# A change to a kernel

A Trainium2 kernel in raw Bass. Each change is traced through the code before it is run; then its result is given, and at the end why.

## The inputs

From the reference program:

~~~python
kernel_name = 'mk_dlrm_tower_d1_rec_r8_5bc315'
~~~

The reference program's inputs, by name, type and shape:

~~~text
r_dense_features: float32 [512, 128]
ids: int32 [512, 26]
tbl_0: float32 [12500, 128]
tbl_1: float32 [1000, 128]
tbl_2: float32 [1250, 128]
tbl_3: float32 [12500, 128]
tbl_4: float32 [125000, 128]
tbl_5: float32 [1250, 128]
tbl_6: float32 [12500, 128]
tbl_7: float32 [12500, 128]
tbl_8: float32 [1250, 128]
tbl_9: float32 [1000, 128]
tbl_10: float32 [1000, 128]
tbl_11: float32 [1000, 128]
tbl_12: float32 [1250, 128]
tbl_13: float32 [1250, 128]
tbl_14: float32 [1250, 128]
tbl_15: float32 [1000, 128]
tbl_16: float32 [1250, 128]
tbl_17: float32 [12500, 128]
tbl_18: float32 [1250, 128]
tbl_19: float32 [1250, 128]
tbl_20: float32 [1250, 128]
tbl_21: float32 [1000, 128]
tbl_22: float32 [1000, 128]
tbl_23: float32 [1250, 128]
tbl_24: float32 [1250, 128]
tbl_25: float32 [1000, 128]
W_top1: float32 [607, 512]
b_top1: float32 [512]
W_top2: float32 [512, 256]
b_top2: float32 [256]
W_top3: float32 [256, 1]
~~~

## The kernel

This version passes the check below.

~~~python
import concourse.bass as bass
from concourse import mybir
from contextlib import ExitStack
F32 = mybir.dt.float32
F32R = mybir.dt.float32r
I32 = mybir.dt.int32
ACT = mybir.ActivationFunctionType
ALU = mybir.AluOpType
P = 128
B = 512
TILES = B // P
ROWS = [12500, 1000, 1250, 12500, 125000, 1250, 12500, 12500, 1250, 1000, 1000, 1000, 1250,
        1250, 1250, 1000, 1250, 12500, 1250, 1250, 1250, 1000, 1000, 1250, 1250, 1000]
NTAB = len(ROWS)
NF = NTAB + 1
SLOTS = 32
ONE_HOT = [1, 9, 10, 11, 15, 21, 22]
GATHERED = [f for f in range(NTAB) if f not in ONE_HOT]
KP = 125
CHUNKS = [ROWS[f] // KP for f in ONE_HOT]
MAXC = max(CHUNKS)
CHUNK0 = [sum(CHUNKS[:i]) for i in range(len(ONE_HOT) + 1)]
NOH, NG = len(ONE_HOT), len(GATHERED)
SLOT_FEATURE = [0] + [f + 1 for f in GATHERED] + [f + 1 for f in ONE_HOT]
GROUP = 4
GROUPS = [list(range(a, min(a + GROUP, NG))) for a in range(0, NG, GROUP)]
NGR = len(GROUPS)
NG_COL = NF - 1
QUADS = P // 32
Q = P // QUADS
CHUNK_Q = 8
NCH = Q // CHUNK_Q
BLOCKS = [(0, 4), (4, 4), (8, 4), (12, 4), (16, 4), (20, 2), (22, 2), (24, 1), (25, 1)]
BLOCK_OFF = [sum(n * (NF - 1 - g) for g, n in BLOCKS[:i]) for i in range(len(BLOCKS) + 1)]
NPAIR = BLOCK_OFF[-1] + 1
KT = NPAIR // P
assert KT * P == NPAIR
BANKS2 = [[0], [1], [2], [3], [4], [5, 6], [7, 8]]
NB2 = len(BANKS2)
HALVES, HB, HQ = 2, B // 2, 2 * Q
H1, H2 = 512, 256
N1, N2 = H1 // P, H2 // P
K1 = KT + 1
OH_RING, IDS_RING = 8, 4
WARM_UP = 9
def pair_rows_of_w1():
    rows = []
    for g0, n in BLOCKS:
        for g in range(g0, g0 + n):
            for f in range(g0 + 1, NF):
                if f <= g:
                    rows.append(None)
                    continue
                i, j = sorted((SLOT_FEATURE[g], SLOT_FEATURE[f]))
                rows.append(P + i * NF - i * (i + 1) // 2 + (j - i - 1))
    return rows
ACT_CHUNK = [(i, c) for i in range(NOH) for c in (3, 7)]
DVE_CHUNK = [(i, c) for i in range(NOH) for c in range(CHUNKS[i]) if (i, c) not in ACT_CHUNK]
def chunks_made(chunks, i):
    return len([k for k in chunks if k[0] <= i])
PIECES = [[(0, 4), (4, CHUNKS[0])]] + [[(0, c)] for c in CHUNKS[1:]]
def pieces_split(i, c=None):
    return sum(len(p) for p in PIECES[:i]) + len([p for p in PIECES[i] if c is None or p[0] <= c])
ALL_GROUPS = [(t, g) for t in range(TILES) for g in range(NGR)]
FIRST_TABLE = 1
EARLY = ALL_GROUPS[:NOH - FIRST_TABLE]
REST = {t: [(t, g) for g in range(NGR) if (t, g) not in EARLY] for t in range(TILES)}
BESIDE_GRAM = {0: REST[1][:NCH], 1: [None, REST[2][0], None, REST[2][1]],
               2: [None, REST[3][0], None, REST[3][1]], 3: []}
AFTER_PAIRS, AFTER_TURN, AFTER_LAYER1 = REST[2][2:3], REST[2][3:4], REST[2][4:]
AFTER_LAYER2, AFTER_LAYER3, LAST_GROUPS = REST[3][2:3], REST[3][3:4], REST[3][4:]
BEFORE_GRAM = {0: REST[0], 1: REST[1][NCH:], 2: AFTER_LAYER1, 3: LAST_GROUPS}
def gram_groups(t):
    return [("group", *k) for k in BEFORE_GRAM[t] + BESIDE_GRAM[t] if k]
def turn_fills(h):
    return [("turn", h, k) for k in range(KT)]
LOOK_ORDER = [("dense",)] + [("group", *k) for k in EARLY] + gram_groups(0) + gram_groups(1)
LOOK_ORDER += [("group", *k) for k in AFTER_PAIRS] + turn_fills(0) + [("group", *k) for k in AFTER_TURN]
LOOK_ORDER += gram_groups(2) + [("layer2", 0, n) for n in range(N2)]
LOOK_ORDER += [("group", *k) for k in AFTER_LAYER2 + AFTER_LAYER3]
LOOK_ORDER += gram_groups(3) + turn_fills(1) + [("layer2", 1, n) for n in range(N2)]
LOOK = {what: n for n, what in enumerate(LOOK_ORDER)}
assert FIRST_TABLE == 1 and all(("group", *k) in LOOK for k in ALL_GROUPS)
def look_on_act(what):
    return what[0] == "layer2" or (what[0] == "group" and what[2] % 2 == 1)
LOOK_ACT = [w for w in LOOK_ORDER if look_on_act(w)]
LOOK_DVE = [w for w in LOOK_ORDER if not look_on_act(w)]
LATE_ORDER = [("table", i) for i in range(NOH)]
for _h in range(HALVES):
    LATE_ORDER += [("layer1", _h, 0), ("layer1", _h, 1), ("layer3", _h)]
LATE = {what: n for n, what in enumerate(LATE_ORDER)}
def late_on_act(what):
    return what[0] == "table"
LATE_ACT = [w for w in LATE_ORDER if late_on_act(w)]
LATE_DVE = [w for w in LATE_ORDER if not late_on_act(w)]
PAIR_BANKS = 4
PAIR_NEED = [max(k for k in range(NB2) if BLOCK_OFF[BANKS2[k][0]] < (kt + 1) * P) for kt in range(KT)]
ROWS_OUT = 3 * 32 + NF
def build(nc, dense, ids_rows, ids_bcast, tables, w1, w2, b2, w3, out):
    with ExitStack() as ctx:
        def sb(name, shape, dt=F32):
            return ctx.enter_context(nc.sbuf_tensor(name, shape, dt))
        def sem(name):
            return ctx.enter_context(nc.semaphore(name))
        idx = sb("idx", [P, TILES, NTAB], I32)
        ids = sb("ids", [P, IDS_RING, B], I32)
        row0 = {c: sb(f"row_of_partition_{c}", [P, c]) for c in sorted(set(CHUNKS))}
        x_rows = sb("x_rows", [P, TILES, P])
        e_rows = sb("e_rows", [P, 2, NG, P])
        table = sb("table", [P, 2, MAXC, P])
        table_hi = sb("table_hi", [P, 2, MAXC, P], F32R)
        table_lo = sb("table_lo", [P, 2, MAXC, P], F32R)
        onehot = sb("onehot", [P, OH_RING, B], F32R)
        distance = sb("distance", [P, 2, B])
        eT = sb("eT", [P, B, SLOTS])
        x_hi = sb("x_hi", [P, B], F32R)
        x_lo = sb("x_lo", [P, B], F32R)
        dots = sb("dots", [P, NG_COL, HQ])
        pair_rows = sb("pair_rows", [HQ, QUADS, NPAIR])
        pT_hi = sb("pT_hi", [P, KT, HB], F32R)
        pT_lo = sb("pT_lo", [P, KT, HB], F32R)
        w1_raw = sb("w1_raw", [P, K1 + 1, H1])
        w1_hi = sb("w1_hi", [P, K1, H1], F32R)
        w1_lo = sb("w1_lo", [P, K1, H1], F32R)
        w2_raw = sb("w2_raw", [P, N1, H2])
        w2_hi = sb("w2_hi", [P, N1, H2], F32R)
        w2_lo = sb("w2_lo", [P, N1, H2], F32R)
        w3_sb = sb("w3_sb", [P, N2])
        b2_sb = sb("b2_sb", [P, N2])
        h1_hi = onehot[:, 0:2, :].rearrange("p a (k b) -> p (a k) b", b=HB)
        h1_lo = onehot[:, 2:4, :].rearrange("p a (k b) -> p (a k) b", b=HB)
        h2 = sb("h2", [P, N2, HB])
        y = sb("y", [1, B])
        ident = sb("ident", [P, P])
        one_col = sb("one_col", [P, P])
        look = ctx.enter_context(nc.psum_tensor("look", [P, 2, B], F32))
        gram = ctx.enter_context(nc.psum_tensor("gram", [P, 2, CHUNK_Q, P], F32))
        late = ctx.enter_context(nc.psum_tensor("late", [P, 2, B], F32))
        idx_in = sem("idx_in")
        ids_in = [sem(f"ids_in{k}") for k in range(IDS_RING)]
        table0_in = [sem(f"table0_in{k}") for k in range(2)]
        table_in = [sem(f"table_in{k}") for k in range(2)]
        x_in = sem("x_in")
        w_in = sem("w_in")
        rows_in = [[sem(f"rows_in{t}_{g}") for g in range(NGR)] for t in range(TILES)]
        y_out = sem("y_out")
        ident_ready = sem("ident_ready")
        row0_ready = sem("row0_ready")
        pads_ready = sem("pads_ready")
        bias_one = sem("bias_one")
        hi_ready = sem("hi_ready")
        lo_ready = sem("lo_ready")
        distance_ready = sem("distance_ready")
        pair_full = sem("pair_full")
        pair_act = sem("pair_act")
        pair_dve = sem("pair_dve")
        onehot_act = sem("onehot_act")
        onehot_dve = sem("onehot_dve")
        onehot_used = sem("onehot_used")
        look_full = sem("look_full")
        look_act = sem("look_act")
        look_dve = sem("look_dve")
        x_hi_ready = sem("x_hi_ready")
        w_sum = sem("w_sum")
        w_hi = sem("w_hi")
        w_lo = sem("w_lo")
        gram_full = sem("gram_full")
        dots_act = sem("dots_act")
        dots_dve = sem("dots_dve")
        late_full = sem("late_full")
        late_act = sem("late_act")
        late_dve = sem("late_dve")
        pT_hi_ready = sem("pT_hi_ready")
        h1_hi_ready = sem("h1_hi_ready")
        block = ctx.enter_context(nc.Block())
        def wait_look_done(eng, what):
            if look_on_act(what):
                eng.wait_ge(look_act, LOOK_ACT.index(what) + 1)
            else:
                eng.wait_ge(look_dve, LOOK_DVE.index(what) + 1)
        def wait_look_full(eng, what):
            eng.wait_ge(look_full, LOOK[what] + 1)
        def wait_late_done(eng, what):
            if late_on_act(what):
                eng.wait_ge(late_act, LATE_ACT.index(what) + 1)
            else:
                eng.wait_ge(late_dve, LATE_DVE.index(what) + 1)
        def wait_pairs_done(eng, h, k):
            fills = h * NB2 + k + 1
            odd = h * (NB2 // 2) + (k + 1) // 2
            eng.wait_ge(pair_act, fills - odd)
            if odd:
                eng.wait_ge(pair_dve, odd)
        def wait_late_full(eng, what):
            eng.wait_ge(late_full, LATE[what] + 1)
        def wait_onehot_free(eng, free):
            if free < 0:
                return
            k = max(a for a in range(NOH) if CHUNK0[a] <= free)
            if free == CHUNK0[k + 1] - 1:
                wait_late_full(eng, ("table", k))
            else:
                eng.wait_ge(onehot_used, free + 1 - k)
        @block.sync
        def _(sp):
            def load_table(i):
                c = CHUNKS[i]
                if i >= 2:
                    sp.wait_ge(lo_ready, pieces_split(i - 2))
                sp.dma_start(table[0:KP, i % 2, 0:c, :],
                             tables[ONE_HOT[i]].rearrange("(p c) d -> p c d", c=c)).then_inc(table_in[i % 2], 16)
            def load_ids(i):
                if i >= IDS_RING:
                    sp.wait_ge(onehot_dve, chunks_made(DVE_CHUNK, i - IDS_RING))
                    sp.wait_ge(onehot_act, chunks_made(ACT_CHUNK, i - IDS_RING))
                sp.dma_start(ids[:, i % IDS_RING, :], ids_bcast[ONE_HOT[i]:ONE_HOT[i] + 1, :].to_broadcast([P, B])
                             ).then_inc(ids_in[i % IDS_RING], 16)
            for k, (a, c) in enumerate(PIECES[0]):
                sp.dma_start(table[0:KP, 0, a:c, :], tables[ONE_HOT[0]].rearrange(
                    "(p c) d -> p c d", c=CHUNKS[0])[:, a:c, :]).then_inc(table0_in[k], 16)
            load_ids(1)
            load_table(1)
            sp.dma_start(x_rows[:, :, :], dense.rearrange("(t p) d -> p t d", p=P)).then_inc(x_in, 16)
            load_ids(2)
            load_ids(3)
            for i in range(2, NOH):
                load_table(i)
                if i + 2 < NOH:
                    load_ids(i + 2)
                if i == NOH - 1:
                    sp.dma_start(w1_raw[:, :, :], w1).then_inc(w_in, 16)
                    sp.dma_start(w2_raw[:, :, :], w2).then_inc(w_in, 16)
                    sp.dma_start(b2_sb[:, :], b2).then_inc(w_in, 16)
                    sp.dma_start(w3_sb[:, :], w3).then_inc(w_in, 16)
            wait_late_done(sp, ("layer3", HALVES - 1))
            sp.dma_start(out, y[:, :]).then_inc(y_out, 16)
            sp.wait_ge(y_out, 16)
        @block.gpsimd
        def _(pool):
            for c in sorted(row0):
                pool.iota(row0[c][:, :], pattern=[[1, c]], base=0, channel_multiplier=c,
                          allow_small_or_imprecise_dtypes=True).then_inc(row0_ready, 1)
            pool.memset(one_col[:, :], 1.0).then_inc(ident_ready, 1)
            pool.wait_ge(ident_ready, 1)
            pool.affine_select(out=ident[:, :], in_=one_col[:, :], compare_op=ALU.is_equal, fill=0.0,
                               base=0, pattern=[[-1, P]], channel_multiplier=1).then_inc(ident_ready, 1)
            pool.memset(pair_rows[:, :, NPAIR - 1:NPAIR], 1.0).then_inc(bias_one, 1)
            pool.wait_ge(idx_in, 16)
            for t, g in ALL_GROUPS:
                if t >= 2:
                    wait_look_full(pool, ("group", t - 2, g))
                for s in GROUPS[g]:
                    f = GATHERED[s]
                    pool.indirect_dma_start(
                        out=e_rows[:, t % 2, s, :], out_offset=None, in_=tables[f][:, :],
                        in_offset=bass.IndirectOffsetOnAxis(ap=idx[:, t, f:f + 1], axis=0)
                    ).then_inc(rows_in[t][g], 16)
        def pair_bank(k):
            bank = k % PAIR_BANKS
            return gram[:, bank // 2, bank % 2 * 4:bank % 2 * 4 + 4, :]
        eT_flat = eT[:, :, :].rearrange("d b s -> d (b s)")
        @block.tensor
        def _(pe):
            def look_bank(what):
                n = LOOK[what]
                if n >= 2:
                    wait_look_done(pe, LOOK_ORDER[n - 2])
                return look[:, n % 2, :]
            def late_bank(what):
                n = LATE[what]
                if n >= 2:
                    wait_late_done(pe, LATE_ORDER[n - 2])
                return late[:, n % 2, :]
            def turn_dense():
                pe.wait_ge(ident_ready, 2)
                pe.wait_ge(x_in, 16)
                bank = look_bank(("dense",))
                for t in range(TILES):
                    last = pe.transpose(bank[:, t * P:(t + 1) * P], x_rows[:, t, :], ident[:, :])
                last.then_inc(look_full, 1)
            def one_hot_product(i):
                bank = late_bank(("table", i))
                for c in range(CHUNKS[i]):
                    if c in [a for a, _ in PIECES[i]]:
                        pe.wait_ge(hi_ready, pieces_split(i, c))
                        pe.wait_ge(lo_ready, pieces_split(i, c))
                    if (i, c) in ACT_CHUNK:
                        pe.wait_ge(onehot_act, ACT_CHUNK.index((i, c)) + 1)
                    else:
                        pe.wait_ge(onehot_dve, DVE_CHUNK.index((i, c)) + 1)
                    hot = onehot[0:KP, (CHUNK0[i] + c) % OH_RING, :]
                    pe.matmul(bank, table_hi[0:KP, i % 2, c, :], hot, start=c == 0, stop=False)
                    last = pe.matmul(bank, table_lo[0:KP, i % 2, c, :], hot, start=False, stop=c == CHUNKS[i] - 1)
                    if c < CHUNKS[i] - 1:
                        last.then_inc(onehot_used, 1)
                last.then_inc(late_full, 1)
            def turn_group(t, g):
                bank = look_bank(("group", t, g))
                pe.wait_ge(rows_in[t][g], 16 * len(GROUPS[g]))
                for k, s in enumerate(GROUPS[g]):
                    last = pe.transpose(bank[:, k * P:(k + 1) * P], e_rows[:, t % 2, s, :], ident[:, :])
                last.then_inc(look_full, 1)
            def gram_tile(t):
                upto = LOOK["group", t, NGR - 1]
                if t == 0:
                    wait_late_done(pe, ("table", NOH - 1))
                    pe.wait_ge(pads_ready, 1)
                pe.wait_ge(look_act, len([w for w in LOOK_ACT if LOOK[w] <= upto]))
                pe.wait_ge(look_dve, len([w for w in LOOK_DVE if LOOK[w] <= upto]))
                if t == 2:
                    wait_pairs_done(pe, 0, NB2 - 1)
                for c in range(NCH):
                    n = t * NCH + c
                    if n >= 2:
                        pe.wait_ge(dots_act, n - 1)
                        pe.wait_ge(dots_dve, n - 1)
                    for q in range(CHUNK_Q):
                        b = t * P + (c * CHUNK_Q + q) * QUADS
                        last = pe.matmul(gram[0:ROWS_OUT, n % 2, q, 0:QUADS * NG_COL],
                                         eT_flat[:, b * SLOTS:b * SLOTS + ROWS_OUT],
                                         eT[:, b:b + QUADS, 0:NG_COL], start=True, stop=True)
                    last.then_inc(gram_full, 1)
                    if c < len(BESIDE_GRAM[t]) and BESIDE_GRAM[t][c]:
                        turn_group(*BESIDE_GRAM[t][c])
            def pairs_half(h):
                pe.wait_ge(dots_act, 2 * (h + 1) * NCH)
                pe.wait_ge(dots_dve, 2 * (h + 1) * NCH)
                for k, blocks in enumerate(BANKS2):
                    if k >= PAIR_BANKS:
                        wait_pairs_done(pe, h, k - PAIR_BANKS)
                    bank = pair_bank(k)
                    g0, g1 = BLOCKS[blocks[0]][0], sum(BLOCKS[blocks[-1]])
                    for g in range(g0, g1):
                        last = pe.transpose(bank[0:HQ, g - g0, 0:ROWS_OUT], dots[0:ROWS_OUT, g, :],
                                            ident[0:ROWS_OUT, 0:ROWS_OUT])
                    last.then_inc(pair_full, 1)
            def turn_pairs(h, k):
                bank = look_bank(("turn", h, k))
                pe.wait_ge(bias_one, 1)
                wait_pairs_done(pe, h, PAIR_NEED[k])
                for j in range(QUADS):
                    last = pe.transpose(bank[:, j * HQ:(j + 1) * HQ], pair_rows[:, j, k * P:(k + 1) * P],
                                        ident[0:HQ, 0:HQ])
                last.then_inc(look_full, 1)
            def layer1_tile(bank, n, k, hi, lo, first, last_one):
                o = bank[:, (n % 2) * HB:(n % 2 + 1) * HB]
                rows = slice(n * P, (n + 1) * P)
                pe.matmul(o, w1_hi[:, k, rows], hi, start=first, stop=False, skip_group_check=True)
                pe.matmul(o, w1_hi[:, k, rows], lo, start=False, stop=False, skip_group_check=True)
                return pe.matmul(o, w1_lo[:, k, rows], hi, start=False, stop=last_one, skip_group_check=True)
            def layer1_dense(h):
                if h == 0:
                    pe.wait_ge(w_hi, 1)
                    pe.wait_ge(w_lo, 1)
                cols = slice(h * HB, (h + 1) * HB)
                for i in range(2):
                    bank = late_bank(("layer1", h, i))
                    for n in (2 * i, 2 * i + 1):
                        layer1_tile(bank, n, KT, x_hi[:, cols], x_lo[:, cols], n % 2 == 0, False)
            def layer1_pairs(h):
                def step(i, k):
                    bank = late[:, LATE["layer1", h, i] % 2, :]
                    wait_look_done(pe, ("turn", h, k))
                    for n in (2 * i, 2 * i + 1):
                        last = layer1_tile(bank, n, k, pT_hi[:, k, :], pT_lo[:, k, :], False, k == KT - 1)
                    return last
                step(0, 0)
                step(1, 0)
                for i in range(2):
                    for k in range(1, KT):
                        last = step(i, k)
                    last.then_inc(late_full, 1)
            def layer2(h):
                if h == 0:
                    pe.wait_ge(w_hi, 2)
                    pe.wait_ge(w_lo, 2)
                banks = [look_bank(("layer2", h, n)) for n in range(N2)]
                def step(n, k):
                    o = banks[n][:, 0:HB]
                    rows = slice(n * P, (n + 1) * P)
                    pe.matmul(o, w2_hi[:, k, rows], h1_hi[:, k, :], start=k == 0, stop=False)
                    pe.matmul(o, w2_hi[:, k, rows], h1_lo[:, k, :], start=False, stop=False)
                    return pe.matmul(o, w2_lo[:, k, rows], h1_hi[:, k, :], start=False, stop=k == N1 - 1)
                wait_late_done(pe, ("layer1", h, 0))
                for n in range(N2):
                    for k in (0, 1):
                        step(n, k)
                wait_late_done(pe, ("layer1", h, 1))
                for n in range(N2):
                    for k in (2, 3):
                        last = step(n, k)
                    last.then_inc(look_full, 1)
            def layer3(h):
                bank = late_bank(("layer3", h))
                for k in range(N2):
                    wait_look_done(pe, ("layer2", h, k))
                    last = pe.matmul(bank[0:1, 0:HB], w3_sb[:, k:k + 1], h2[:, k, :], start=k == 0, stop=k == N2 - 1)
                last.then_inc(late_full, 1)
            def groups(ks):
                for k in ks:
                    turn_group(*k)
            pe.wait_ge(ident_ready, 2)
            for _ in range(WARM_UP):
                pe.matmul(gram[:, 0, 0, :], ident[:, :], ident[:, :], start=True, stop=True)
            for i in range(NOH):
                one_hot_product(i)
                if i >= FIRST_TABLE:
                    turn_group(*EARLY[i - FIRST_TABLE])
                else:
                    turn_dense()
            groups(BEFORE_GRAM[0])
            gram_tile(0)
            groups(BEFORE_GRAM[1])
            layer1_dense(0)
            gram_tile(1)
            pairs_half(0)
            groups(AFTER_PAIRS)
            for k in range(KT):
                turn_pairs(0, k)
            groups(AFTER_TURN)
            layer1_pairs(0)
            groups(BEFORE_GRAM[2])
            gram_tile(2)
            layer2(0)
            groups(AFTER_LAYER2)
            layer3(0)
            groups(AFTER_LAYER3)
            layer1_dense(1)
            groups(BEFORE_GRAM[3])
            gram_tile(3)
            pairs_half(1)
            for k in range(KT):
                turn_pairs(1, k)
            layer1_pairs(1)
            layer2(1)
            layer3(1)
        def group_copy(eng, copy, t, g, done):
            what = ("group", t, g)
            n = len(GROUPS[g])
            wait_look_full(eng, what)
            s = 1 + GROUPS[g][0]
            copy(eT[:, t * P:(t + 1) * P, s:s + n].rearrange("d b f -> d f b"),
                 look[:, LOOK[what] % 2, 0:n * P].rearrange("d (f b) -> d f b", f=n)).then_inc(done, 1)
        def dots_copy(copy, t, c, j):
            n = t * NCH + c
            rows = slice(32 * j, min(32 * j + 32, ROWS_OUT))
            q0 = (t % 2) * Q + c * CHUNK_Q
            return copy(dots[rows, :, q0:q0 + CHUNK_Q].rearrange("f g q -> f q g"),
                        gram[rows, n % 2, :, j * NG_COL:(j + 1) * NG_COL])
        def pair_copy(copy, k):
            first = BLOCKS[BANKS2[k][0]][0]
            for blk in BANKS2[k]:
                g0, ng = BLOCKS[blk]
                src = pair_bank(k)[0:HQ, g0 - first:g0 - first + ng, :].rearrange(
                    "q g (j f) -> q g j f", j=QUADS)[:, :, :, g0 + 1:NF]
                dst = pair_rows[:, :, BLOCK_OFF[blk]:BLOCK_OFF[blk + 1]].rearrange(
                    "q j (g w) -> q g j w", g=ng)
                last = copy(dst, src)
            return last
        def turned(h, k):
            src = look[:, LOOK["turn", h, k] % 2, 0:HB].rearrange("p (j q) -> p j q", j=QUADS)
            return [src] + [t[:, k, :].rearrange("p (q j) -> p j q", j=QUADS) for t in (pT_hi, pT_lo)]
        @block.scalar
        def _(act):
            def copy(dst, src):
                return act.activation(dst, src, ACT.Copy)
            def split_hi(i):
                if i >= 2:
                    wait_late_full(act, ("table", i - 2))
                for k, (a, c) in enumerate(PIECES[i]):
                    if i == 0:
                        act.wait_ge(table0_in[k], 16)
                    else:
                        act.wait_ge(table_in[i % 2], 16 * (i // 2 + i % 2))
                    copy(table_hi[0:KP, i % 2, a:c, :], table[0:KP, i % 2, a:c, :]).then_inc(hi_ready, 1)
            def one_hot(i, c):
                n = ACT_CHUNK.index((i, c))
                free = CHUNK0[i] + c - OH_RING
                act.activation(distance[0:KP, n % 2, :], ids[0:KP, i % IDS_RING, :], ACT.Abs,
                               bias=row0[CHUNKS[i]][0:KP, c:c + 1], scale=-1.0).then_inc(distance_ready, 1)
                wait_onehot_free(act, free)
                act.wait_ge(distance_ready, n + 1)
                act.activation(onehot[0:KP, (free + OH_RING) % OH_RING, :], distance[0:KP, n % 2, :], ACT.Relu,
                               bias=1.0, scale=-1.0).then_inc(onehot_act, 1)
            def table_copy(i):
                wait_late_full(act, ("table", i))
                copy(eT[:, :, 1 + NG + i], late[:, LATE["table", i] % 2, :]).then_inc(late_act, 1)
            act.dma_start(idx[:, :, :], ids_rows).then_inc(idx_in, 16)
            act.dma_start(ids[:, 0, :], ids_bcast[ONE_HOT[0]:ONE_HOT[0] + 1, :].to_broadcast([P, B])
                          ).then_inc(ids_in[0], 16)
            act.wait_ge(row0_ready, len(row0))
            split_hi(0)
            def groups(ks):
                for k in ks:
                    if look_on_act(("group", *k)):
                        group_copy(act, copy, *k, look_act)
            def one_hots(i, c):
                if i < NOH:
                    if c == ACT_CHUNK[0][1]:
                        act.wait_ge(ids_in[i % IDS_RING], 16 * (i // IDS_RING + 1))
                    one_hot(i, c)
            one_hots(0, 3)
            one_hots(0, 7)
            for i in range(NOH):
                if i + 1 < NOH:
                    split_hi(i + 1)
                if i:
                    one_hots(i, 7)
                one_hots(i + 1, 3)
                if i == 1:
                    wait_look_full(act, ("dense",))
                    bank = look[:, LOOK["dense",] % 2, :]
                    copy(eT[:, :, 0], bank)
                    copy(x_hi[:, :], bank).then_inc(x_hi_ready, 1)
                if i >= 1:
                    table_copy(i - 1)
                if i - 1 >= FIRST_TABLE:
                    groups([EARLY[i - 1 - FIRST_TABLE]])
            table_copy(NOH - 1)
            groups(EARLY[-1:])
            act.wait_ge(w_in, 16 * 4)
            act.wait_ge(w_sum, 1)
            copy(w1_hi[:, :, :], w1_raw[:, 0:K1, :]).then_inc(w_hi, 1)
            def dots_tile(t):
                if t == 2:
                    act.wait_ge(pair_full, NB2)
                for c in range(NCH):
                    act.wait_ge(gram_full, t * NCH + c + 1)
                    dots_copy(copy, t, c, 0)
                    dots_copy(copy, t, c, 1).then_inc(dots_act, 1)
                    groups([k for k in BESIDE_GRAM[t][c:c + 1] if k])
            def pairs_half(h):
                if h:
                    wait_look_full(act, ("turn", h - 1, KT - 1))
                for k in range(0, NB2, 2):
                    act.wait_ge(pair_full, h * NB2 + k + 1)
                    pair_copy(copy, k).then_inc(pair_act, 1)
            def turn_hi(h):
                if h:
                    wait_late_full(act, ("layer1", h - 1, 1))
                for k in range(KT):
                    wait_look_full(act, ("turn", h, k))
                    src, hi, _ = turned(h, k)
                    copy(hi, src).then_inc(pT_hi_ready, 1)
            def h1_split(h):
                if h:
                    wait_look_full(act, ("layer2", h - 1, N2 - 1))
                for i in range(2):
                    wait_late_full(act, ("layer1", h, i))
                    act.activation(h1_hi[:, 2 * i:2 * i + 2, :], late[:, LATE["layer1", h, i] % 2, :].rearrange(
                        "n (k b) -> n k b", k=2), ACT.Relu).then_inc(h1_hi_ready, 1)
            def h2_relu(h):
                if h:
                    wait_late_full(act, ("layer3", h - 1))
                for n in range(N2):
                    wait_look_full(act, ("layer2", h, n))
                    act.activation(h2[:, n, :], look[:, LOOK["layer2", h, n] % 2, 0:HB],
                                   ACT.Relu, bias=b2_sb[:, n:n + 1]).then_inc(look_act, 1)
            groups(BEFORE_GRAM[0])
            dots_tile(0)
            copy(w2_hi[:, :, :], w2_raw[:, :, :]).then_inc(w_hi, 1)
            groups(BEFORE_GRAM[1])
            dots_tile(1)
            pairs_half(0)
            groups(AFTER_PAIRS)
            turn_hi(0)
            groups(AFTER_TURN)
            h1_split(0)
            groups(BEFORE_GRAM[2])
            dots_tile(2)
            h2_relu(0)
            groups(AFTER_LAYER2 + AFTER_LAYER3 + BEFORE_GRAM[3])
            dots_tile(3)
            pairs_half(1)
            turn_hi(1)
            h1_split(1)
            h2_relu(1)
        @block.vector
        def _(dve):
            copy = dve.tensor_copy
            def split_lo(i):
                for a, c in PIECES[i]:
                    dve.wait_ge(hi_ready, pieces_split(i, a))
                    dve.tensor_tensor(table_lo[0:KP, i % 2, a:c, :], table[0:KP, i % 2, a:c, :],
                                      table_hi[0:KP, i % 2, a:c, :].bitcast(F32), ALU.subtract
                                      ).then_inc(lo_ready, 1)
            def one_hot(i, c):
                n = CHUNK0[i] + c
                wait_onehot_free(dve, n - OH_RING)
                dve.tensor_scalar(onehot[0:KP, n % OH_RING, :], ids[0:KP, i % IDS_RING, :],
                                  row0[CHUNKS[i]][0:KP, c:c + 1], None, ALU.is_equal).then_inc(onehot_dve, 1)
            dve.memset(eT[:, :, NF:SLOTS], 0.0).then_inc(pads_ready, 1)
            dve.wait_ge(row0_ready, len(row0))
            def groups(ks):
                for k in ks:
                    if not look_on_act(("group", *k)):
                        group_copy(dve, copy, *k, look_dve)
            def one_hots(i, mine):
                for c in mine:
                    one_hot(i, c)
            mine = [c for a, c in DVE_CHUNK if a == 0]
            dve.wait_ge(ids_in[0], 16)
            one_hots(0, mine[:2])
            split_lo(0)
            one_hots(0, mine[2:])
            for i in range(NOH):
                if i + 1 < NOH:
                    split_lo(i + 1)
                    dve.wait_ge(ids_in[(i + 1) % IDS_RING], 16 * ((i + 1) // IDS_RING + 1))
                    one_hots(i + 1, [c for a, c in DVE_CHUNK if a == i + 1])
                if i == 1:
                    dve.wait_ge(x_hi_ready, 1)
                    dve.tensor_tensor(x_lo[:, :], look[:, LOOK["dense",] % 2, :], x_hi[:, :].bitcast(F32),
                                      ALU.subtract).then_inc(look_dve, 1)
                if i - 1 >= FIRST_TABLE:
                    groups([EARLY[i - 1 - FIRST_TABLE]])
            dve.wait_ge(w_in, 16 * 4)
            dve.tensor_tensor(w1_raw[:, KT, :], w1_raw[:, KT, :], w1_raw[:, KT + 1, :], ALU.add
                              ).then_inc(w_sum, 1)
            groups(EARLY[-1:])
            def dots_tile(t):
                if t == 2:
                    dve.wait_ge(pair_full, NB2)
                for c in range(NCH):
                    dve.wait_ge(gram_full, t * NCH + c + 1)
                    dots_copy(copy, t, c, 2)
                    dots_copy(copy, t, c, 3).then_inc(dots_dve, 1)
                    groups([k for k in BESIDE_GRAM[t][c:c + 1] if k])
            def pairs_half(h):
                if h:
                    wait_look_full(dve, ("turn", h - 1, KT - 1))
                for k in range(1, NB2, 2):
                    dve.wait_ge(pair_full, h * NB2 + k + 1)
                    pair_copy(copy, k).then_inc(pair_dve, 1)
            def turn_lo(h):
                for k in range(KT):
                    dve.wait_ge(pT_hi_ready, KT * h + k + 1)
                    src, hi, lo = turned(h, k)
                    dve.tensor_tensor(lo, src, hi.bitcast(F32), ALU.subtract).then_inc(look_dve, 1)
            def h1_rest(h):
                for i in range(2):
                    dve.wait_ge(h1_hi_ready, 2 * h + i + 1)
                    rows = slice(2 * i, 2 * i + 2)
                    dve.scalar_tensor_tensor(out=h1_lo[:, rows, :],
                                             in0=late[:, LATE["layer1", h, i] % 2, :].rearrange(
                                                 "n (k b) -> n k b", k=2),
                                             scalar=0.0, in1=h1_hi[:, rows, :].bitcast(F32),
                                             op0=ALU.max, op1=ALU.subtract).then_inc(late_dve, 1)
            def y_copy(h):
                wait_late_full(dve, ("layer3", h))
                copy(y[0:1, h * HB:(h + 1) * HB], late[0:1, LATE["layer3", h] % 2, 0:HB]).then_inc(late_dve, 1)
            groups(BEFORE_GRAM[0])
            dve.wait_ge(w_hi, 1)
            dve.tensor_tensor(w1_lo[:, :, :], w1_raw[:, 0:K1, :], w1_hi[:, :, :].bitcast(F32), ALU.subtract
                              ).then_inc(w_lo, 1)
            dots_tile(0)
            groups(BEFORE_GRAM[1])
            dots_tile(1)
            dve.wait_ge(w_hi, 2)
            dve.tensor_tensor(w2_lo[:, :, :], w2_raw[:, :, :], w2_hi[:, :, :].bitcast(F32), ALU.subtract
                              ).then_inc(w_lo, 1)
            pairs_half(0)
            groups(AFTER_PAIRS)
            turn_lo(0)
            groups(AFTER_TURN)
            h1_rest(0)
            groups(BEFORE_GRAM[2])
            dots_tile(2)
            groups(AFTER_LAYER2)
            y_copy(0)
            groups(AFTER_LAYER3 + BEFORE_GRAM[3])
            dots_tile(3)
            pairs_half(1)
            turn_lo(1)
            h1_rest(1)
            y_copy(1)
def kernel(**inputs):
    import numpy as np
    import concourse.bacc as bacc
    from concourse.bass_utils import run_bass_kernel_spmd
    ids = np.ascontiguousarray(inputs["ids"])
    w1 = np.ascontiguousarray(inputs["W_top1"])
    npairs = NF * (NF - 1) // 2
    w1_rows = np.zeros((NPAIR + 2 * P, H1), w1.dtype)
    w1_rows[NPAIR - 1] = inputs["b_top1"]
    for n, r in enumerate(pair_rows_of_w1()):
        if r is not None:
            w1_rows[n] = w1[r]
    w1_rows[NPAIR:NPAIR + P] = w1[0:P]
    w1_rows[NPAIR + P:] = w1[P + npairs:]
    arrays = {
        "dense": np.ascontiguousarray(inputs["r_dense_features"]),
        "ids_rows": np.ascontiguousarray(ids.reshape(TILES, P, NTAB).transpose(1, 0, 2)),
        "ids_bcast": np.ascontiguousarray(ids.T),
        "w1": np.ascontiguousarray(w1_rows.reshape(K1 + 1, P, H1).transpose(1, 0, 2)),
        "w2": np.ascontiguousarray(np.asarray(inputs["W_top2"]).reshape(N1, P, H2).transpose(1, 0, 2)),
        "b2": np.ascontiguousarray(np.asarray(inputs["b_top2"]).reshape(N2, P).T),
        "w3": np.ascontiguousarray(np.asarray(inputs["W_top3"]).reshape(N2, P).T),
    }
    for f in range(NTAB):
        arrays[f"tbl_{f}"] = np.ascontiguousarray(inputs[f"tbl_{f}"])
    nc = bacc.Bacc("TRN2", target_bir_lowering=False, num_devices=1)
    ap = {name: nc.dram_tensor(f"in_{name}", a.shape, mybir.dt.from_np(a.dtype), kind="ExternalInput").ap()
          for name, a in arrays.items()}
    out = nc.dram_tensor("out_y", (1, B), F32, kind="ExternalOutput").ap()
    build(nc, ap["dense"], ap["ids_rows"], ap["ids_bcast"], [ap[f"tbl_{f}"] for f in range(NTAB)],
          ap["w1"], ap["w2"], ap["b2"], ap["w3"], out)
    r = run_bass_kernel_spmd(nc, [{f"in_{name}": a for name, a in arrays.items()}], core_ids=[0])
    return r.results[0]["out_y"].reshape(B, 1)
~~~

## The check

Each version is built for the chip and then run in the instruction-level simulator with its race detector on. The run must end, and the outputs must be finite and agree with the reference within bounds. A version can fail by a data race, a semaphore race, a deadlock, NaN or inf, wrong values, a read of memory that it has not written, or a refusal by the build. The simulator fills memory that was never written with NaN and refuses most reads of bytes that still belong to an earlier tile.

## Change 1, to the kernel above

~~~diff
--- before.py
+++ after.py
@@ -41,7 +41,10 @@
 H1, H2 = 512, 256
 N1, N2 = H1 // P, H2 // P
 K1 = KT + 1
-OH_RING, IDS_RING = 8, 4
+OH_RING, IDS_RING = 8, 2
+FOR_ACT, FOR_DVE = 0, 1
+SPLIT_P = 112
+IDS_AHEAD = 2
 WARM_UP = 9
 def pair_rows_of_w1():
     rows = []
@@ -96,14 +99,17 @@
 PAIR_BANKS = 4
 PAIR_NEED = [max(k for k in range(NB2) if BLOCK_OFF[BANKS2[k][0]] < (kt + 1) * P) for kt in range(KT)]
 ROWS_OUT = 3 * 32 + NF
-def build(nc, dense, ids_rows, ids_bcast, tables, w1, w2, b2, w3, out):
+def build(nc, dense, ids_rows, ids_hot, tables, w1, w2, b2, w3, out):
     with ExitStack() as ctx:
         def sb(name, shape, dt=F32):
             return ctx.enter_context(nc.sbuf_tensor(name, shape, dt))
         def sem(name):
             return ctx.enter_context(nc.semaphore(name))
         idx = sb("idx", [P, TILES, NTAB], I32)
-        ids = sb("ids", [P, IDS_RING, B], I32)
+        ids_in_sb = sb("ids_in_sb", [NOH, B], I32)
+        ids_f = sb("ids_f", [NOH, B], F32R)
+        pick_f = sb("pick_f", [NOH, NOH, P])
+        pick = sb("pick", [NOH, NOH, P], F32R)
         row0 = {c: sb(f"row_of_partition_{c}", [P, c]) for c in sorted(set(CHUNKS))}
         x_rows = sb("x_rows", [P, TILES, P])
         e_rows = sb("e_rows", [P, 2, NG, P])
@@ -137,7 +143,10 @@
         gram = ctx.enter_context(nc.psum_tensor("gram", [P, 2, CHUNK_Q, P], F32))
         late = ctx.enter_context(nc.psum_tensor("late", [P, 2, B], F32))
         idx_in = sem("idx_in")
-        ids_in = [sem(f"ids_in{k}") for k in range(IDS_RING)]
+        ids_in = sem("ids_in")
+        pick_ready = sem("pick_ready")
+        pick_rounded = sem("pick_rounded")
+        ids_full = sem("ids_full")
         table0_in = [sem(f"table0_in{k}") for k in range(2)]
         table_in = [sem(f"table_in{k}") for k in range(2)]
         x_in = sem("x_in")
@@ -207,26 +216,17 @@
                 c = CHUNKS[i]
                 if i >= 2:
                     sp.wait_ge(lo_ready, pieces_split(i - 2))
-                sp.dma_start(table[0:KP, i % 2, 0:c, :],
-                             tables[ONE_HOT[i]].rearrange("(p c) d -> p c d", c=c)).then_inc(table_in[i % 2], 16)
-            def load_ids(i):
-                if i >= IDS_RING:
-                    sp.wait_ge(onehot_dve, chunks_made(DVE_CHUNK, i - IDS_RING))
-                    sp.wait_ge(onehot_act, chunks_made(ACT_CHUNK, i - IDS_RING))
-                sp.dma_start(ids[:, i % IDS_RING, :], ids_bcast[ONE_HOT[i]:ONE_HOT[i] + 1, :].to_broadcast([P, B])
-                             ).then_inc(ids_in[i % IDS_RING], 16)
+                rows = tables[ONE_HOT[i]].rearrange("(p c) d -> p c d", c=c)
+                for lo, hi in ((0, SPLIT_P), (SPLIT_P, KP)):
+                    sp.dma_start(table[lo:hi, i % 2, 0:c, :], rows[lo:hi, :, :]).then_inc(table_in[i % 2], 16)
             for k, (a, c) in enumerate(PIECES[0]):
-                sp.dma_start(table[0:KP, 0, a:c, :], tables[ONE_HOT[0]].rearrange(
-                    "(p c) d -> p c d", c=CHUNKS[0])[:, a:c, :]).then_inc(table0_in[k], 16)
-            load_ids(1)
+                rows = tables[ONE_HOT[0]].rearrange("(p c) d -> p c d", c=CHUNKS[0])
+                for lo, hi in ((0, SPLIT_P), (SPLIT_P, KP)):
+                    sp.dma_start(table[lo:hi, 0, a:c, :], rows[lo:hi, a:c, :]).then_inc(table0_in[k], 16)
             load_table(1)
             sp.dma_start(x_rows[:, :, :], dense.rearrange("(t p) d -> p t d", p=P)).then_inc(x_in, 16)
-            load_ids(2)
-            load_ids(3)
             for i in range(2, NOH):
                 load_table(i)
-                if i + 2 < NOH:
-                    load_ids(i + 2)
                 if i == NOH - 1:
                     sp.dma_start(w1_raw[:, :, :], w1).then_inc(w_in, 16)
                     sp.dma_start(w2_raw[:, :, :], w2).then_inc(w_in, 16)
@@ -244,6 +244,10 @@
             pool.wait_ge(ident_ready, 1)
             pool.affine_select(out=ident[:, :], in_=one_col[:, :], compare_op=ALU.is_equal, fill=0.0,
                                base=0, pattern=[[-1, P]], channel_multiplier=1).then_inc(ident_ready, 1)
+            pool.memset(pick_f[:, :, :], 1.0).then_inc(pick_ready, 1)
+            pool.wait_ge(pick_ready, 1)
+            pool.affine_select(out=pick_f[:, :, :], in_=pick_f[:, :, :], compare_op=ALU.is_equal, fill=0.0,
+                               base=0, pattern=[[-1, NOH], [0, P]], channel_multiplier=1).then_inc(pick_ready, 1)
             pool.memset(pair_rows[:, :, NPAIR - 1:NPAIR], 1.0).then_inc(bias_one, 1)
             pool.wait_ge(idx_in, 16)
             for t, g in ALL_GROUPS:
@@ -258,6 +262,8 @@
         def pair_bank(k):
             bank = k % PAIR_BANKS
             return gram[:, bank // 2, bank % 2 * 4:bank % 2 * 4 + 4, :]
+        def ids_bank(i, eng):
+            return gram[:, eng, i % IDS_RING * 4:i % IDS_RING * 4 + 4, :].rearrange("p q c -> p (q c)")
         eT_flat = eT[:, :, :].rearrange("d b s -> d (b s)")
         @block.tensor
         def _(pe):
@@ -399,11 +405,20 @@
             def groups(ks):
                 for k in ks:
                     turn_group(*k)
+            def spread_ids(i):
+                for eng in (FOR_ACT, FOR_DVE):
+                    last = pe.matmul(ids_bank(i, eng), pick[:, i, :], ids_f[:, :], start=True, stop=True)
+                last.then_inc(ids_full, 1)
             pe.wait_ge(ident_ready, 2)
             for _ in range(WARM_UP):
                 pe.matmul(gram[:, 0, 0, :], ident[:, :], ident[:, :], start=True, stop=True)
+            pe.wait_ge(pick_rounded, 2)
+            for i in range(IDS_AHEAD):
+                spread_ids(i)
             for i in range(NOH):
                 one_hot_product(i)
+                if i + IDS_AHEAD < NOH:
+                    spread_ids(i + IDS_AHEAD)
                 if i >= FIRST_TABLE:
                     turn_group(*EARLY[i - FIRST_TABLE])
                 else:
@@ -469,14 +484,14 @@
                     wait_late_full(act, ("table", i - 2))
                 for k, (a, c) in enumerate(PIECES[i]):
                     if i == 0:
-                        act.wait_ge(table0_in[k], 16)
+                        act.wait_ge(table0_in[k], 16 * 2)
                     else:
-                        act.wait_ge(table_in[i % 2], 16 * (i // 2 + i % 2))
+                        act.wait_ge(table_in[i % 2], 16 * 2 * (i // 2 + i % 2))
                     copy(table_hi[0:KP, i % 2, a:c, :], table[0:KP, i % 2, a:c, :]).then_inc(hi_ready, 1)
             def one_hot(i, c):
                 n = ACT_CHUNK.index((i, c))
                 free = CHUNK0[i] + c - OH_RING
-                act.activation(distance[0:KP, n % 2, :], ids[0:KP, i % IDS_RING, :], ACT.Abs,
+                act.activation(distance[0:KP, n % 2, :], ids_bank(i, FOR_ACT)[0:KP, :], ACT.Abs,
                                bias=row0[CHUNKS[i]][0:KP, c:c + 1], scale=-1.0).then_inc(distance_ready, 1)
                 wait_onehot_free(act, free)
                 act.wait_ge(distance_ready, n + 1)
@@ -486,8 +501,7 @@
                 wait_late_full(act, ("table", i))
                 copy(eT[:, :, 1 + NG + i], late[:, LATE["table", i] % 2, :]).then_inc(late_act, 1)
             act.dma_start(idx[:, :, :], ids_rows).then_inc(idx_in, 16)
-            act.dma_start(ids[:, 0, :], ids_bcast[ONE_HOT[0]:ONE_HOT[0] + 1, :].to_broadcast([P, B])
-                          ).then_inc(ids_in[0], 16)
+            act.dma_start(ids_in_sb[:, :], ids_hot).then_inc(ids_in, 16)
             act.wait_ge(row0_ready, len(row0))
             split_hi(0)
             def groups(ks):
@@ -497,7 +511,7 @@
             def one_hots(i, c):
                 if i < NOH:
                     if c == ACT_CHUNK[0][1]:
-                        act.wait_ge(ids_in[i % IDS_RING], 16 * (i // IDS_RING + 1))
+                        act.wait_ge(ids_full, i + 1)
                     one_hot(i, c)
             one_hots(0, 3)
             one_hots(0, 7)
@@ -587,10 +601,14 @@
             def one_hot(i, c):
                 n = CHUNK0[i] + c
                 wait_onehot_free(dve, n - OH_RING)
-                dve.tensor_scalar(onehot[0:KP, n % OH_RING, :], ids[0:KP, i % IDS_RING, :],
+                dve.tensor_scalar(onehot[0:KP, n % OH_RING, :], ids_bank(i, FOR_DVE)[0:KP, :],
                                   row0[CHUNKS[i]][0:KP, c:c + 1], None, ALU.is_equal).then_inc(onehot_dve, 1)
             dve.memset(eT[:, :, NF:SLOTS], 0.0).then_inc(pads_ready, 1)
             dve.wait_ge(row0_ready, len(row0))
+            dve.wait_ge(pick_ready, 2)
+            dve.tensor_copy(pick[:, :, :], pick_f[:, :, :]).then_inc(pick_rounded, 1)
+            dve.wait_ge(ids_in, 16)
+            dve.tensor_copy(ids_f[:, :], ids_in_sb[:, :]).then_inc(pick_rounded, 1)
             def groups(ks):
                 for k in ks:
                     if not look_on_act(("group", *k)):
@@ -599,14 +617,14 @@
                 for c in mine:
                     one_hot(i, c)
             mine = [c for a, c in DVE_CHUNK if a == 0]
-            dve.wait_ge(ids_in[0], 16)
+            dve.wait_ge(ids_full, 1)
             one_hots(0, mine[:2])
             split_lo(0)
             one_hots(0, mine[2:])
             for i in range(NOH):
                 if i + 1 < NOH:
                     split_lo(i + 1)
-                    dve.wait_ge(ids_in[(i + 1) % IDS_RING], 16 * ((i + 1) // IDS_RING + 1))
+                    dve.wait_ge(ids_full, i + 2)
                     one_hots(i + 1, [c for a, c in DVE_CHUNK if a == i + 1])
                 if i == 1:
                     dve.wait_ge(x_hi_ready, 1)
@@ -691,7 +709,7 @@
     arrays = {
         "dense": np.ascontiguousarray(inputs["r_dense_features"]),
         "ids_rows": np.ascontiguousarray(ids.reshape(TILES, P, NTAB).transpose(1, 0, 2)),
-        "ids_bcast": np.ascontiguousarray(ids.T),
+        "ids_hot": np.ascontiguousarray(ids.T[ONE_HOT]),
         "w1": np.ascontiguousarray(w1_rows.reshape(K1 + 1, P, H1).transpose(1, 0, 2)),
         "w2": np.ascontiguousarray(np.asarray(inputs["W_top2"]).reshape(N1, P, H2).transpose(1, 0, 2)),
         "b2": np.ascontiguousarray(np.asarray(inputs["b_top2"]).reshape(N2, P).T),
@@ -703,7 +721,7 @@
     ap = {name: nc.dram_tensor(f"in_{name}", a.shape, mybir.dt.from_np(a.dtype), kind="ExternalInput").ap()
           for name, a in arrays.items()}
     out = nc.dram_tensor("out_y", (1, B), F32, kind="ExternalOutput").ap()
-    build(nc, ap["dense"], ap["ids_rows"], ap["ids_bcast"], [ap[f"tbl_{f}"] for f in range(NTAB)],
+    build(nc, ap["dense"], ap["ids_rows"], ap["ids_hot"], [ap[f"tbl_{f}"] for f in range(NTAB)],
           ap["w1"], ap["w2"], ap["b2"], ap["w3"], out)
     r = run_bass_kernel_spmd(nc, [{f"in_{name}": a for name, a in arrays.items()}], core_ids=[0])
     return r.results[0]["out_y"].reshape(B, 1)
~~~

### Trace

1. The diff, in order.
 - Constants: `IDS_RING` becomes 2; `FOR_ACT, FOR_DVE`, `SPLIT_P = 112` and `IDS_AHEAD = 2` are new.
 - SBUF: `ids` goes; `ids_in_sb`, `ids_f`, `pick_f` and `pick` come.
 - Semaphores: the `ids_in` list becomes one; `pick_ready`, `pick_rounded` and `ids_full` are new.
 - Sync: `load_ids` goes; each table load becomes two DMAs (partitions 0–111 and 112–124).
 - Pool: builds `pick_f`.
 - `ids_bank` places ids in the `gram` PSUM tensor; PE gains `spread_ids`.
 - Scalar and vector: waits doubled for tables, ids read from `ids_bank`, two rounding copies.
 - Host: `ids_hot` replaces `ids_bcast`.

2. Constants first. Every `ROWS[f]` for f in `ONE_HOT` is 1000, so `CHUNKS` is eight times seven, `CHUNK0[i] = 8i`, `row0` has one tensor, and `PIECES[0] = [(0,4),(4,8)]`. `ACT_CHUNK` holds chunks 3 and 7 of each table.

3. Does SBUF still hold it? Bytes per partition: idx 416, row0 32, x_rows 2048, e_rows 2·19·512 = 19456, three tables 24576, onehot 16384, distance 4096, eT 65536, x_hi/x_lo 4096, dots 26·64·4 = 6656. `NPAIR` = 360+12+8+2+1+1 = 384, so pair_rows takes 6144 and pT 6144. w1 takes 10240+8192+8192, w2 12288, w3 and b2 16, h2 2048, y 2048, ident and one_col 1024. The sum is 199632. The new four add 2048+2048+3584+3584 = 11264, giving 210896. The Trainium skill's SBUF page leaves about 208 KiB after the descriptor scratch, or 212992. About 2 KiB remains; rounding of the few tiny tensors costs tens of bytes. It fits, narrowly.

4. Which PSUM banks do the ids use? `gram` is [128, 2, 8, 128] fp32: four banks. `gram[:, eng, i % 2 * 4 : +4, :]` is 512 fp32, exactly one bank. ACT has banks 0 and 1 of `gram`, DVE has 2 and 3. The two readers therefore never share a bank, and one matmul's 512 columns stay within one bank.

5. Can PE overwrite or touch a bank still being read? `spread_ids(0)` and `(1)` fill parities 0 and 1. After `one_hot_product(0)` comes `spread_ids(2)`, parity 0. The product waits for every chunk of table 0 on `onehot_act` or `onehot_dve`. The DVE increment sits on the `tensor_scalar` that reads the bank. The ACT increment sits on the Relu, which follows `act.wait_ge(distance_ready, n + 1)`, so the Abs that reads the bank is complete. Middle trip: `spread_ids(5)` follows product 3, whose chunks are 24..31, all waited for. Last: `spread_ids(6)` after product 4. Meanwhile the readers may be in table i+1, the other parity, other banks. No collision.

6. Neighbours in `gram`: the warm-up matmuls write part of ACT's parity-0 bank before `spread_ids(0)` on the same queue, and the tensor page has matmuls complete in program order. `spread_ids(0)` then uses `start=True`. `gram_tile(0)` comes after product 6, so reads of tables 5 and 6 are finished before it writes.

7. Is each bank filled before it is read? `ids_full` counts one per table, placed on the second of two matmuls. ACT waits `i + 1` at chunk 3; chunk 7 of the same table follows on its queue. DVE waits 1, then `i + 2` for table i+1: 2 for table 1, 5 for table 4, 7 for table 6. PE raises it to 7 in total. All values agree.

8. Can the new waits make a cycle? DVE at loop trip i wants spread i+1, which for i ≥ 1 follows product i-1. That product needs hi, lo and hot chunks of table i-1, all issued by DVE in earlier trips, and ACT's chunk (i-1, 7), issued in trip i-1 of ACT. At i = 1: spread 2 precedes `turn_dense`, so DVE makes table 2 before its `x_hi_ready` wait. ACT in trip i has already passed `split_hi(i + 1)`, which itself waits for `late_full` of table i-1; spread i+1 is the next thing on PE after that and waits on nothing. At the last, i = 5 wants 7, after product 4. The look banks: `EARLY[1]`, after product 2, needs dense done, which DVE does at trip 1 with only spread 2 in front. No cycle.

9. Startup: DVE waits `row0_ready`, `pick_ready` 2, `ids_in` 16. Pool reaches its second `pick_ready` increment before `idx_in`; ACT issues the ids DMA before any wait. PE then waits `pick_rounded` 2, both increments from DVE. Nothing here depends on PE.

10. Is `pick` right? Memset 1, a semaphore wait, then an in-place select with value p − j + 0·column: ones stay where p == j. So `pick[:, i, :]` is a 7×128 block with row i ones, and `pick.T @ ids_f` gives row i of the ids on all 128 partitions. The wait closes the Pool-to-Pool dependency, and DVE reads only after count 2. Both matmul operands are written as F32R by converting copies, as int32 and fp32 sources allow. Ids are below 1000, ten bits, and the sum has one nonzero term. The skill gives no F32R mantissa width; ones and ten-bit integers should survive a rounding meant for hi/lo splitting. All seven partitions of each operand are written.

11. Are the new reads legal? ACT and DVE each read one PSUM tensor in fp32, with the bias or scalar from SBUF; the writes go to SBUF. Pool touches only SBUF. `is_equal` compares fp32 integers with the iota.

12. Split table loads: 112 + 13 = 125 partitions, both with +16. Wait for i=1 is 32, i=2 32, i=3 64, i=4 64, i=5 and 6 96. Only a full total of both DMAs reaches it, and load i+2 is issued only after `lo_ready` of table i, itself after the hi wait passed, so later increments cannot fill the count. `table0_in` waits 32 per piece. Closed.

13. Removed waits: `load_ids` waited on hot counts to guard ring reuse; step 5's waits in the product now guard the PSUM ring. `ids_hot` is [7, 512], matching `ids_in_sb` and its order matches `ONE_HOT`.

14. Weighing: no fault was followed to a failure. The riskiest new access is `spread_ids(i + 2)` writing banks that ACT and DVE have just read; the `onehot_act` and `onehot_dve` waits per chunk in `one_hot_product` close it. The remaining doubts are the 2 KiB of SBUF slack and a builder rule on the new F32R copies. The forecast is that the version passes.

Verdict before the run: it passes the check (chance of passing: 86 in 100).

### Result

The version passed the check. It also gave the right result on a Trainium2 chip.

## Why change 1 passed

A near version failed with a data race:

~~~text
PsumBankConflict: PSUM bank conflict (core 0): Activation READ(gram) and the earlier DVE READ(gram) both use PSUM bank 2, partitions 0-31, and nothing orders them: the earlier instruction is DVE instruction #11 and engine Activation is only synchronized with DVE instructions through #3.
[cut]
~~~

From that version to this one:

~~~diff
--- before.py
+++ after.py
@@ -42,5 +42,6 @@
 N1, N2 = H1 // P, H2 // P
 K1 = KT + 1
-OH_RING, IDS_RING = 8, 4
+OH_RING, IDS_RING = 8, 2
+FOR_ACT, FOR_DVE = 0, 1
 SPLIT_P = 112
 IDS_AHEAD = 2
@@ -262,6 +263,6 @@
             bank = k % PAIR_BANKS
             return gram[:, bank // 2, bank % 2 * 4:bank % 2 * 4 + 4, :]
-        def ids_bank(i):
-            return gram[:, i % IDS_RING // 2, i % 2 * 4:i % 2 * 4 + 4, :].rearrange("p q c -> p (q c)")
+        def ids_bank(i, eng):
+            return gram[:, eng, i % IDS_RING * 4:i % IDS_RING * 4 + 4, :].rearrange("p q c -> p (q c)")
         eT_flat = eT[:, :, :].rearrange("d b s -> d (b s)")
         @block.tensor
@@ -406,5 +407,7 @@
                     turn_group(*k)
             def spread_ids(i):
-                pe.matmul(ids_bank(i)[:, :], pick[:, i, :], ids_f[:, :], start=True, stop=True).then_inc(ids_full, 1)
+                for eng in (FOR_ACT, FOR_DVE):
+                    last = pe.matmul(ids_bank(i, eng), pick[:, i, :], ids_f[:, :], start=True, stop=True)
+                last.then_inc(ids_full, 1)
             pe.wait_ge(ident_ready, 2)
             for _ in range(WARM_UP):
@@ -489,5 +492,5 @@
                 n = ACT_CHUNK.index((i, c))
                 free = CHUNK0[i] + c - OH_RING
-                act.activation(distance[0:KP, n % 2, :], ids_bank(i)[0:KP, :], ACT.Abs,
+                act.activation(distance[0:KP, n % 2, :], ids_bank(i, FOR_ACT)[0:KP, :], ACT.Abs,
                                bias=row0[CHUNKS[i]][0:KP, c:c + 1], scale=-1.0).then_inc(distance_ready, 1)
                 wait_onehot_free(act, free)
@@ -599,5 +602,5 @@
                 n = CHUNK0[i] + c
                 wait_onehot_free(dve, n - OH_RING)
-                dve.tensor_scalar(onehot[0:KP, n % OH_RING, :], ids_bank(i)[0:KP, :],
+                dve.tensor_scalar(onehot[0:KP, n % OH_RING, :], ids_bank(i, FOR_DVE)[0:KP, :],
                                   row0[CHUNKS[i]][0:KP, c:c + 1], None, ALU.is_equal).then_inc(onehot_dve, 1)
             dve.memset(eT[:, :, NF:SLOTS], 0.0).then_inc(pads_ready, 1)
~~~

The likeliest break is the ids moving from SBUF into PSUM, where the scalar engine's Abs and the vector engine's `tensor_scalar` read the same table's ids with no wait between them. `return gram[:, eng, i % IDS_RING * 4:i % IDS_RING * 4 + 4, :]` keeps this right: each slice is 512 fp32, one 2 KiB bank. ACT gets gram banks 0 and 1, DVE banks 2 and 3.

The near version's `ids_bank(i)` gave both engines one bank. For table 0 that is gram bank 0. `look` takes two banks before it, so this is PSUM bank 2, the bank in the message. The message names ACT READ(gram) and DVE instruction #11, READ(gram), unordered; the source lines are likely the Abs and an `is_equal` of one table. The rule comes from the message and the PSUM page: two engines must not use one bank and quadrant at once, reads against reads included.

Overwriting is closed separately. `spread_ids(i + IDS_AHEAD)` follows `one_hot_product(i)`, which waits on `onehot_act` or `onehot_dve` for all eight chunks. ACT's count comes after `act.wait_ge(distance_ready, n + 1)`, so the Abs has finished reading. In the kernel before the change the ids lay in SBUF, so these two reads shared no PSUM bank.

The trace in hindsight. The forecast was right. Step 4 decided it by counting the banks per reader; step 5 closed the overwrite. Step 8 is false in "hi, lo and hot chunks of table i-1, all issued by DVE": the hi pieces come from `split_hi` on the scalar engine, which increments `hi_ready`, and chunks 3 and 7 are ACT's. It also places ACT's chunk (i-1, 7) in trip i-1, but `one_hots(0, 7)` runs before the loop. Its "with only spread 2 in front" holds for the new waits alone: DVE's chunks of table 2 also wait for product 1 through `onehot_used`. The finding of no cycle stands, since ACT issues `split_hi(i-1)` before its trip i-1 and product 1 comes before product 2 and `EARLY[1]` on PE. The SBUF sum recounts to 210896 bytes against about 208 KiB. The result settles that slack of about 2 KiB, and it settles the F32R copies, where step 10 rested on a guess about rounding: the build took them and the values agreed.

To carry over. When data that two engines read without mutual waits moves from SBUF to PSUM, compute each reader's bank from the slice, since two reads of one bank and quadrant already conflict; then check that the refill waits on both readers' completion.
